# A change to a kernel

A Trainium2 kernel in raw Bass. Each change is traced through the code before it is run; then its result is given, and at the end why.

## The inputs

From the reference program:

~~~python
kernel_name = 'mk_vit_tower_cls_d2_tok_img512_r4_6244b1'
~~~

The reference program's inputs, by name, type and shape:

~~~text
x: float32 [32, 3, 64, 64]
cls_tok: float32 [1, 1, 128]
L0_tok_W: float32 [128, 768]
L0_tok_b: float32 [128]
L0_attn_wq: complex64 [8, 16, 16]
L0_attn_wk: complex64 [8, 16, 16]
L0_attn_wv: complex64 [8, 16, 16]
L0_attn_w1: complex64 [128, 128]
L0_attn_w2: complex64 [128, 128]
L0_attn_gn_scale: float32 [128]
L0_attn_gn_bias: float32 [128]
L0_ffn_gate_w: float32 [8, 128]
L0_ffn_gate_b: float32 [8]
L0_ffn_sw1: float32 [2, 512, 128]
L0_ffn_sb1: float32 [2, 512]
L0_ffn_sw2: float32 [2, 128, 512]
L0_ffn_sb2: float32 [2, 128]
L0_ffn_rw1: float32 [8, 512, 128]
L0_ffn_rb1: float32 [8, 512]
L0_ffn_rw2: float32 [8, 128, 512]
L0_ffn_rb2: float32 [8, 128]
L1_attn_w_qkv: float32 [128, 1536]
L1_attn_b_qkv: float32 [1536]
L1_attn_th1: float32 [8, 8]
L1_attn_th2: float32 [8, 8]
L1_attn_w_out: float32 [512, 128]
L1_attn_b_out: float32 [128]
L1_ffn_Wg: float32 [128, 32]
L1_ffn_W1: float32 [32, 128, 128]
L1_ffn_b1: float32 [32, 128]
L1_ffn_W2: float32 [32, 128, 128]
L1_ffn_b2: float32 [32, 128]
~~~

## The kernel

This version passes the check below. Parts that the changes do not touch are left out, as marked.

~~~python
from contextlib import ExitStack
import numpy as np
import concourse.bass as bass
from concourse import mybir
F32 = mybir.dt.float32
I32 = mybir.dt.int32
U32 = mybir.dt.uint32
F32R = mybir.dt.float32r
BF16 = mybir.dt.bfloat16
ALU = mybir.AluOpType
ACT = mybir.ActivationFunctionType
AX = mybir.AxisListType
B, S, D = 32, 17, 128
T = B * S
IMGS = 7
GT = IMGS * S
G = -(-T // GT)
KC = 6
H, E16 = 8, 16
EA, FF, FC = 10, 512, 4
NS = 2
ER = EA - NS
BS = 128
NB = (2 * T + ER * (BS - 1)) // BS
QUADS = NB // 4
REGION = 1024
REGION_BITS = 10
ROOMS = 64 * BS
RW = D + 4
SPARE = 16 * BS
RING = 3
WRING = 8
NX = 8
STEPS = 4
WIDE = FF + FC + FC * D
SHARED_BANKS = (6, 7, 6, 7, 6)
DH = 64
HALF = T // 2
HC = 4
EM = 32
CAP = int(np.ceil(1.25 * 2 * T / EM))
PAIRS = EM // 2
ROOM = 64
TAKEN = 48
WHOLE = 112
WHOLE_LAST = 64
STRIDE = 1024
PIECES = ((0, 2), (2, 8), (8, PAIRS))
LAST = G - 1
BY_POW = 2
FILLS = 32
ROUTER_BANK = (0, 1, 0, 1, 5)
TURN_BANK = (5, 0, 0, 0)
FILL_BANK = (7, None, 0, 2)
VG_BANKS = (5, 6, 7, 5, 6)
V_BANKS = (4, 7, 6, 3)
EPS = 1e-5
def rows(g):
    return min(GT, T - g * GT)
def cols(g):
    return slice(g * GT, g * GT + rows(g))
def build(nc, dram, out):
    with ExitStack() as ctx:
        def sb(name, shape, dt=F32):
            return ctx.enter_context(nc.sbuf_tensor(name, shape, dt))
        def sb_in(scope, name, shape, dt=F32):
            return scope.enter_context(nc.sbuf_tensor(name, shape, dt))
        def sem(name):
            return ctx.enter_context(nc.semaphore(name))
        ps = ctx.enter_context(nc.psum_tensor("ps", [128, 8, 512], F32))
# ... lines 71 to 85 left out
        ones_row = sb("ones_row", [NS, 128])
        b1_cols = sb("b1_cols", [128, NS * FC])
        b2_all = sb("b2_all", [128, ER, D])
        one = sb("one", [128, 1])
# ... lines 90 to 103 left out
        before = sb("before", [GT, GT], BF16)
# ... lines 105 to 151 left out
        with ExitStack() as experts0:
            w1_s = sb_in(experts0, "w1_s", [128, NS, FF])
            w2_s = sb_in(experts0, "w2_s", [128, NS, FC, D])
            w_ring = sb_in(experts0, "w_ring", [128, WRING, WIDE])
        m1 = sb("m1", [128, EM, D])
# ... lines 157 to 189 left out
        with ExitStack() as hidden0:
            hid_s = sb_in(hidden0, "hid_s", [128, NS, FC, T])
            xb = sb_in(hidden0, "xb", [128, NB, RW])
            xbT = sb_in(hidden0, "xbT", [128, NB, BS])
            hid_b = sb_in(hidden0, "hid_b", [128, RING, FC, BS])
            o_sb = sb_in(hidden0, "o_sb", [128, NB, D])
            o_tok = sb_in(hidden0, "o_tok", [GT, G, 2, D])
# ... lines 197 to 228 left out
        dve_step = sem("dve_step")
# ... lines 230 to 259 left out
        rooms_zero = sem("rooms_zero")
        picks_ready = sem("picks_ready")
        pick_marked = sem("pick_marked")
        first2_ready = sem("first2_ready")
# ... lines 264 to 288 left out
        up_done = sem("up_done")
# ... lines 290 to 331 left out
        rooms = nc.dram_tensor("rooms", (ROOMS, RW), F32).ap()
        rooms2 = nc.dram_tensor("rooms2", (EM * STRIDE, RW), F32).ap()
        o_rows = nc.dram_tensor("o_rows", (SPARE + 2 * T, D), F32).ap()
# ... lines 335 to 338 left out
        def whole(g):
            return WHOLE if g < LAST else WHOLE_LAST
        def pair_rows():
            return o_rows[SPARE:, :].rearrange("(t k) d -> t (k d)", k=2)
        def load_main(eng, tile, loaded_sem, g):
            n = whole(g)
            eng.dma_start(tile[0:n, g, :, :].rearrange("p k d -> p (k d)"),
                          pair_rows()[g * GT:g * GT + n]).then_inc(loaded_sem, 16)
        def load_rest(eng, tile, rest_sem):
            eng.dma_start(tile[WHOLE:GT, 0:LAST, :, :].rearrange("p g k d -> p g (k d)"),
                          pair_rows()[0:LAST * GT].rearrange("(g p) c -> p g c", p=GT)[WHOLE:GT]).then_inc(rest_sem, 16)
            eng.dma_start(tile[WHOLE_LAST:rows(LAST), LAST, :, :].rearrange("p k d -> p (k d)"),
                          pair_rows()[LAST * GT + WHOLE_LAST:T]).then_inc(rest_sem, 16)
        def here(eng, *names):
            for n in names:
                eng.wait_ge(loaded[n], landed[n])
        def halves(ap):
            return ap.rearrange("p (a n) -> p a n", a=2)
        @blk.sync
        def _(sp):
            def load(name, dst, src):
                sp.dma_start(dst, src).then_inc(loaded[name], 16)
# ... lines 361 to 438 left out
            def load(name, dst, src):
                pool.dma_start(dst, src).then_inc(loaded[name], 16)
# ... lines 441 to 458 left out
            def rstd(nth, groups=range(G)):
                for g in groups:
                    pool.wait_ge(var_ready, nth * G + g + 1)
                    nc.gpsimd.tensor_tensor(ln_rstd[:, g:g + 1], ln_var[:, g:g + 1], minus_half[:],
                                            ALU.pow).then_inc(rstd_ready, 1)
# ... lines 464 to 468 left out
            def gates(g):
                n = rows(g)
                pool.wait_ge(silu_ready, g + 1)
                nc.gpsimd.tensor_tensor(gate_s[0:n, g, :], gate[0:n, g, :], gn_scale[0:n, :],
                                        ALU.mult).then_inc(gates_ready, 1)
                nc.gpsimd.tensor_tensor(gate_o[0:n, g, :], gate[0:n, g, :], gn_bias[0:n, :],
                                        ALU.mult).then_inc(gates_ready, 1)
            def scatter(g):
                n = rows(g)
                pool.wait_ge(room_ready, (1, 3, 3, 5, 5)[g])
                pool.wait_ge(xm_ready, g + 1)
                for k in range(2):
                    nc.gpsimd.indirect_dma_start(
                        rooms[:], bass.IndirectOffsetOnAxis(ap=room[0:n, g, k:k + 1], axis=0),
                        xm[0:n, g, k, :], None).then_inc(scattered, 16)
            def spread_rows(b):
                pool.wait_ge(block_out, b + 1)
                nc.gpsimd.indirect_dma_start(
                    o_rows[:], bass.IndirectOffsetOnAxis(ap=result_row[:, b:b + 1], axis=0),
                    o_sb[:, b, :], None).then_inc(o_scattered, 16)
# ... lines 489 to 511 left out
            def scatter2(g):
                n = rows(g)
                pool.wait_ge(slot_ready, g + 1)
                pool.wait_ge(xn_ready, 3 * G + g + 1)
                for k in range(2):
                    if k == 1:
                        pool.wait_ge(xm_ready, G + g + 1)
                    nc.gpsimd.indirect_dma_start(
                        rooms2[:], bass.IndirectOffsetOnAxis(ap=slot[0:n, g, k:k + 1], axis=0),
                        xm[0:n, g, k, :], None).then_inc(scattered2, 16)
            def spread_rows2(j):
                past_ = ROOM + TAKEN
                pool.wait_ge(o2_ready, j + 1)
                nc.gpsimd.indirect_dma_start(
                    o_rows[:], bass.IndirectOffsetOnAxis(ap=result_row2[0:past_, j:j + 1], axis=0),
                    o2_sb[0:past_, j, :], None).then_inc(o2_scattered, 16)
# ... lines 528 to 534 left out
        def _(act):
            def turn_out(layer, groups=range(G)):
                for g in groups:
                    act.wait_ge(xn_turned, layer * G + g + 1)
                    nc.scalar.copy(xT[:, cols(g)], ps[:, TURN_BANK[layer] + g % 2, 0:rows(g)]).then_inc(xT_ready, 1)
# ... lines 540 to 551 left out
            def values_out0(g):
                n = rows(g)
                act.wait_ge(vg_done, g + 1)
                nc.scalar.copy(vg[0:n, g, :], ps[0:n, VG_BANKS[g], 0:2 * D + E16]).then_inc(vg_out, 1)
                nc.scalar.activation(gate[0:n, g, :], ps[0:n, VG_BANKS[g], 2 * D:3 * D],
                                     ACT.Silu).then_inc(silu_ready, 1)
            def heads_out(g):
                if g >= 2:
                    act.wait_ge(yc_done, g - 1)
                act.wait_ge(y_done, g + 1)
                nc.scalar.copy(yT_raw[:, g % 2, :, 0:rows(g)],
                               ps[:, 4, 0:2 * GT].rearrange("p (j n) -> p j n", j=2)[:, :, 0:rows(g)]
                               ).then_inc(yT_out, 1)
            def squares(g):
                n = rows(g)
                act.wait_ge(yc_done, g + 1)
                nc.scalar.activation(sq[0:n, g % 2, :, 0:E16], ps[0:n, 5, 0:D].rearrange("p (h e) -> p h e", h=H), ACT.Square,
                                     scale=E16 ** -0.5).then_inc(sq_ready, 1)
            def head_root(g):
                n = rows(g)
                act.wait_ge(gn_inv_ready, g + 1)
                own = slice(g * H, (g + 1) * H)
                nc.scalar.activation(gn_rstd[0:n, own], gn_inv[0:n, own], ACT.Sqrt).then_inc(grstd_ready, 1)
            def z_out(g):
                act.wait_ge(z_turned, g + 1)
                nc.scalar.copy(zT[:, cols(g)], ps[:, 6, 0:rows(g)]).then_inc(zT_ready, 1)
            def deviation(g, nth=1):
                act.wait_ge(aggr_ready, nth * G + g + 1)
                nc.scalar.activation(ln_std[:, g:g + 1], mv[:, g, 1:2], ACT.Sqrt, bias=eps_col[:, 0:1]).then_inc(std_ready, 1)
            def second_copy(g, nth=1):
                act.wait_ge(xn_ready, nth * G + g + 1)
                act.wait_ge(ids_ready, 1)
                nc.scalar.copy(xm[0:rows(g), g, 1, 0:D], xm[0:rows(g), g, 0, 0:D]).then_inc(xm_ready, 1)
            def tokens_out(g):
                turn_out(1, range(g, g + 1))
# ... lines 587 to 630 left out
            for e in range(NS):
                for c in range(FC):
                    act.wait_ge(up_done, e * FC + (c + 1))
                    nc.scalar.activation(halves(hid_s[:, e, c]), ps[:, 2 * (c % 2):2 * (c % 2) + 2, 0:HALF],
                                         ACT.Gelu, bias=b1_cols[:, e * FC + c:e * FC + c + 1]).then_inc(hid_ready, 1)
            act.wait_ge(top_shifted, 1)
            nc.scalar.activation(top_e[:], top_e[:], ACT.Exp).then_inc(top_exp, 1)
            nc.scalar.activation(warm[:], eps_col[0:1, 0:1], ACT.Gelu)
            for b in range(NB):
                act.wait_ge(block_up, b + 1)
                if b >= RING:
                    act.wait_ge(block_down, b - RING + 1)
                for c in range(FC):
                    nc.scalar.activation(hid_b[:, b % RING, c, :], ps[:, b % 2, c * BS:(c + 1) * BS], ACT.Gelu,
                                         bias=w_ring[:, b % WRING, FF + c:FF + c + 1]).then_inc(block_hid, 1)
# ... lines 646 to 654 left out
            def probs_out(g):
                bank = 5 if g < LAST else 2
                act.wait_ge(p_turned, g + 1)
                nc.scalar.copy(pT[:, g % 2, :, 0:rows(g)],
                               ps[0:HC * S, bank, 0:256].rearrange("p (c n) -> p c n", c=2)[:, :, 0:rows(g)]
                               ).then_inc(pT_ready, 1)
            def exponents(g):
                n = rows(g)
                act.wait_ge(mix_read, g + 1)
                nc.scalar.activation(sm_e[0:n, g % 2], sm_e[0:n, g % 2], ACT.Exp).then_inc(sme_ready, 1)
            def attn_out(g, p):
                n = rows(g)
                act.wait_ge(attn_turned, 2 * g + p + 1)
                nc.scalar.copy(attnT[0:n, g % 2, p, :, 0:n],
                               ps[0:n, 4 + 3 * p, 0:4 * GT].rearrange("p (c n) -> p c n", c=4)[:, :, 0:n]
                               ).then_inc(attnT_ready, 1)
            def attended_out(g):
                act.wait_ge(pv_done, g + 1)
                nc.scalar.copy(aoT[:, g % 2, :, 0:rows(g)],
                               ps[:, 3, 0:4 * GT].rearrange("p (c n) -> p c n", c=4)[:, :, 0:rows(g)]
                               ).then_inc(ao_ready, 1)
            def deviation3(g):
                act.wait_ge(aggr_ready, 3 * G + g + 1)
                nc.scalar.activation(ln_std[:, g:g + 1], mv[:, g, 1:2], ACT.Sqrt, bias=eps_col[:, 0:1]).then_inc(std_ready, 1)
            def router_out(g):
                act.wait_ge(xn_turned, 3 * G + g + 1)
                nc.scalar.copy(xT[:, cols(g)], ps[:, ROUTER_BANK[g], 0:rows(g)]).then_inc(xT_ready, 1)
# ... lines 682 to 723 left out
            def rectified(j):
                act.wait_ge(up2_done, j + 1)
                for half in range(2):
                    e = 2 * j + half
                    at = 2 * ROOM * half + ROOM * half
                    nc.scalar.activation(hid2[:, e, :], ps[:, 2 + j % 2, at:at + ROOM],
                                         ACT.Relu, bias=moe_b1[:, e:e + 1]).then_inc(hid2_ready, 1)
# ... lines 731 to 742 left out
        def _(dve):
            steps = [0]
            def step(ins):
                steps[0] += 1
                ins.then_inc(dve_step, 1)
                dve.wait_ge(dve_step, steps[0])
            def stats(nth, g):
                dve.wait_ge(h_joined, nth * G + g + 1)
                nc.vector.bn_stats(bn[:, g, :], h[:, g, :]).then_inc(stats_ready, 1)
            def aggregate(nth, g):
                dve.wait_ge(stats_ready, nth * G + g + 1)
                nc.vector.bn_aggr(mv[:, g, :], bn[:, g, :]).then_inc(aggr_ready, 1)
            def variance(nth, g):
                dve.wait_ge(aggr_ready, nth * G + g + 1)
                nc.vector.tensor_scalar(ln_var[:, g:g + 1], mv[:, g, 1:2], EPS, None,
                                        ALU.add).then_inc(var_ready, 1)
            def normalise(nth, g):
                dve.wait_ge(rstd_ready, max(nth - 1, 0) * G + g + 1)
                nc.vector.tensor_scalar(xn[:, g, :], h[:, g, :], mv[:, g, 0:1], ln_rstd[:, g:g + 1],
                                        ALU.subtract, ALU.mult).then_inc(xn_ready, 1)
            def layernorm(nth, join):
                for t in range(G + 4):
                    if t < G:
                        join(t).then_inc(h_joined, 1)
                    for late, piece in ((1, stats), (2, aggregate), (3, variance), (4, normalise)):
                        if 0 <= t - late < G:
                            piece(nth, t - late)
            nc.vector.memset(filler[:], 1.0).then_inc(filler_ready, 1)
            dve.wait_ge(zeroed, 1)
            def embedded(g):
                dve.wait_ge(embed_done, g + 1)
                return nc.vector.tensor_copy(h[0:rows(g), g, :], ps[0:rows(g), g, 0:D])
# ... lines 775 to 786 left out
            def decayed(g):
                n = rows(g)
                if g >= 2:
                    dve.wait_ge(y_done, g - 1)
                for r in range(4):
                    dve.wait_ge(s_done, 4 * g + r + 1)
                    src = ps[0:n, r, 0:4 * GT].rearrange("p (j a n) -> p j a n", j=2, a=2)[:, :, :, 0:n]
                    nc.vector.tensor_tensor(sd[0:n, g % 2, r, :, :, 0:n], src,
                                            decay[0:n, r, :, 0:n].unsqueeze(2).to_broadcast([n, 2, 2, n]),
                                            ALU.mult).then_inc(s_out, 1)
            def heads(ap):
                return ap.rearrange("p (h e) -> p h e", h=H)
            def head_var(g):
                n = rows(g)
                own = slice(g * H, (g + 1) * H)
                dve.wait_ge(sq_ready, g + 1)
                nc.vector.tensor_reduce(gn_var[0:n, own], sq[0:n, g % 2], AX.X, ALU.add).then_inc(gvar_ready, 1)
                dve.wait_ge(gates_ready, 2 * g + 2)
                nc.vector.tensor_tensor(z[0:n, g, :], ps[0:n, 5, 0:D], gate_s[0:n, g, :],
                                        ALU.mult).then_inc(yc_gated, 1)
                dve.wait_ge(gvar_ready, g + 1)
                nc.vector.reciprocal(gn_inv[0:n, own], gn_var[0:n, own]).then_inc(gn_inv_ready, 1)
            def scale_heads(g):
                n = rows(g)
                dve.wait_ge(yc_gated, g + 1)
                dve.wait_ge(grstd_ready, g + 1)
                nc.vector.tensor_tensor(heads(z[0:n, g, :]), heads(z[0:n, g, :]),
                                        gn_rstd[0:n, g * H:(g + 1) * H].unsqueeze(2).to_broadcast([n, H, E16]),
                                        ALU.mult).then_inc(z_scaled, 1)
            def retained(g):
                n = rows(g)
                dve.wait_ge(ret_done, g + 1)
                nc.vector.tensor_tensor(h[0:n, g, :], ps[0:n, 7, 0:D], h[0:n, g, :], ALU.add).then_inc(h_joined, 1)
            def root_inverse(g, nth=1):
                dve.wait_ge(std_ready, g + 1)
                nc.vector.reciprocal(ln_rstd[:, g:g + 1], ln_std[:, g:g + 1]).then_inc(var_ready, 1)
            def normalised(g, nth=1):
                n = rows(g)
                dve.wait_ge(var_ready, nth * G + g + 1)
                nc.vector.tensor_scalar(xm[0:n, g, 0, 0:D], h[0:n, g, :], mv[0:n, g, 0:1], ln_rstd[0:n, g:g + 1],
                                        ALU.subtract, ALU.mult).then_inc(xn_ready, 1)
            def pick(g):
                n = rows(g)
                dve.wait_ge(logits_done, g + 1)
                own = ps[0:n, 2 + g % 2, 0:ER]
                step(nc.vector.max(top8[0:n, g, :], own))
                nc.vector.max_index(top_i[0:n, g, :], top8[0:n, g, :], own).then_inc(picks_ready, 1)
            def mark(g, count):
                n = rows(g)
                own = slice(g, g + count)
                shape = [n, count, 2, ER]
                dve.wait_ge(picks_ready, g + count)
                nc.vector.tensor_tensor(first2[0:n, own], iota[0:n, 0:ER].unsqueeze(1).unsqueeze(1).to_broadcast(shape),
                                        top_i[0:n, own, 0:2].unsqueeze(3).to_broadcast(shape),
                                        ALU.is_equal).then_inc(pick_marked, count)
                dve.wait_ge(pick_marked, g + count)
                nc.vector.tensor_tensor(either[0:n, own], first2[0:n, own, 0, :], first2[0:n, own, 1, :],
                                        ALU.add).then_inc(first2_ready, count)
            def place(g, count):
                n = rows(g)
                dve.wait_ge(room_done, g + count)
                at = ps[0:n, 4, 0:count * ER].rearrange("p (g e) -> p g e", e=ER).unsqueeze(2).to_broadcast([n, count, 2, ER])
                step(nc.vector.tensor_tensor(room_of[0:n, 0:2 * count].rearrange("p (g k) e -> p g k e", k=2),
                                             first2[0:n, g:g + count], at, ALU.mult))
                with nc.allow_low_precision(reason="whole numbers below 2**24"):
                    nc.vector.tensor_reduce(room[0:n, g:g + count, :].rearrange("p g k -> p (g k)"), room_of[0:n, 0:2 * count],
                                            AX.X, ALU.add).then_inc(room_ready, count)
# ... lines 854 to 924 left out
            def turned_out(b):
                dve.wait_ge(xb_turned, b + 1)
                nc.vector.tensor_copy(xbT[:, b, :], ps[:, 2 + b % 2, 0:BS]).then_inc(xbT_ready, 1)
                nc.vector.tensor_tensor(result_row[:, b:b + 1], xb[:, b, D:D + 1].bitcast(U32), spare_row[:, b:b + 1], ALU.max)
            def shared_joined(g):
                n = rows(g)
                dve.wait_ge(shared_done, g + 1)
                nc.vector.tensor_tensor(h[0:n, g, :], ps[0:n, SHARED_BANKS[g], 0:D], h[0:n, g, :],
                                        ALU.add).then_inc(shared_added, 1)
            def block_biased(b):
                if b < ER:
                    bias = b2_all[:, b, :]
                else:
                    own = dve.value_load(block_of[0:1, b - ER:b - ER + 1], min_val=0, max_val=ER - 1)
                    bias = b2_all[:, bass.ds(own, 1), :].rearrange("p a d -> p (a d)")
                dve.wait_ge(block_down, b + 1)
                nc.vector.tensor_tensor(o_sb[:, b, :], ps[:, 4 + b % 2, 0:D], bias, ALU.add).then_inc(block_out, 1)
# ... lines 942 to 959 left out
            def experts_joined(g):
                n = rows(g)
                dve.wait_ge(o_loaded[g], 16)
                dve.wait_ge(o_rest_loaded, 32)
                dve.wait_ge(shared_added, g + 1)
                nc.vector.scalar_tensor_tensor(h[0:n, g, :], o_tok[0:n, g, 0, :], pair_w[0:n, g, 0:1], h[0:n, g, :],
                                               ALU.mult, ALU.add).then_inc(first_added, 1)
            def pair_joined(g):
                n = rows(g)
                dve.wait_ge(first_added, g + 1)
                nc.vector.scalar_tensor_tensor(h[0:n, g, :], o_tok[0:n, g, 1, :], pair_w[0:n, g, 1:2],
                                               h[0:n, g, :], ALU.mult, ALU.add).then_inc(h_joined, 1)
# ... lines 972 to 988 left out
            def values_out(g):
                n = rows(g)
                dve.wait_ge(v_done, g + 1)
                nc.vector.tensor_tensor(v1[0:n, g, :], ps[0:n, V_BANKS[g % 4], :], b_v[0:n, :],
                                        ALU.add).then_inc(v_out, 1)
            def mask_dots(g):
                n = rows(g)
                if g >= 2:
                    dve.wait_ge(mix_done, g - 1)
                for p in range(2):
                    dve.wait_ge(dots_done, 2 * g + p + 1)
                    src = ps[0:n, p, 0:4 * GT].rearrange("p (c n) -> p c n", c=4)[:, :, 0:n]
                    nc.vector.tensor_tensor(dots_m[0:n, g % 2, p, :, 0:n], src,
                                            block_scaled[0:n, 0:n].unsqueeze(1).to_broadcast([n, 4, n]),
                                            ALU.mult).then_inc(dots_out, 1)
            def softmaxed(g):
                n = rows(g)
                dve.wait_ge(mix_done, g + 1)
                mixed = ps[0:n, 2, 0:H * S].rearrange("p (h m) -> p h m", h=H)
                step(nc.vector.tensor_reduce(sm_max[0:n, g % 2], mixed, AX.X, ALU.max))
                nc.vector.tensor_tensor(sm_e[0:n, g % 2], mixed,
                                        sm_max[0:n, g % 2].unsqueeze(2).to_broadcast([n, H, S]),
                                        ALU.subtract).then_inc(mix_read, 1)
            def weights_sum(g):
                n = rows(g)
                dve.wait_ge(sme_ready, g + 1)
                step(nc.vector.tensor_reduce(sm_sum[0:n, g % 2], sm_e[0:n, g % 2], AX.X, ALU.add))
            def weights_divided(g):
                n = rows(g)
                step(nc.vector.reciprocal(sm_sum[0:n, g % 2], sm_sum[0:n, g % 2]))
                nc.vector.tensor_tensor(sm_p[0:n, g % 2], sm_e[0:n, g % 2],
                                        sm_sum[0:n, g % 2].unsqueeze(2).to_broadcast([n, H, S]),
                                        ALU.mult).then_inc(smp_ready, 1)
            def attended(g):
                n = rows(g)
                dve.wait_ge(proj1_done, g + 1)
                nc.vector.tensor_tensor(h[0:n, g, :], ps[0:n, 6, 0:D], h[0:n, g, :],
                                        ALU.add).then_inc(h_joined, 1)
                stats(3, g)
            def masked(g, p):
                n = rows(g)
                bank = 5 if g < LAST else 2
                dve.wait_ge(mix2_done, g + 1)
                if g >= 2:
                    dve.wait_ge(attn_turned, 2 * g - 2)
                src = ps[0:n, bank, 0:H * S].rearrange("p (h m) -> p h m", h=H)[:, 4 * p:4 * p + 4]
                nc.vector.tensor_tensor(
                    attn[0:n, g % 2, 4 * p:4 * p + 4, 0:n].rearrange("p h (b m) -> p h b m", m=S),
                    src.unsqueeze(2).to_broadcast([n, 4, n // S, S]),
                    block[0:n, 0:n].rearrange("p (b m) -> p b m", m=S).unsqueeze(1).to_broadcast(
                        [n, 4, n // S, S]), ALU.mult).then_inc(attn_ready, 1)
            def normalised3(g):
                n = rows(g)
                if g < BY_POW:
                    dve.wait_ge(rstd_ready, 2 * G + g + 1)
                else:
                    dve.wait_ge(std_ready, G + g - BY_POW + 1)
                    step(nc.vector.reciprocal(ln_rstd[:, g:g + 1], ln_std[:, g:g + 1]))
                nc.vector.tensor_scalar(xm[0:n, g, 0, 0:D], h[0:n, g, :], mv[0:n, g, 0:1], ln_rstd[0:n, g:g + 1],
                                        ALU.subtract, ALU.mult).then_inc(xn_ready, 1)
            def pick2(g):
                n = rows(g)
                dve.wait_ge(logits_done, G + g + 1)
                own = ps[0:n, ROUTER_BANK[g], GT:GT + EM]
                step(nc.vector.max(top8[0:n, g, :], own))
                nc.vector.max_index(top_i[0:n, g, :], top8[0:n, g, :], own).then_inc(picks_ready, 1)
            def mark2(g):
                n = rows(g)
                shape = [n, 2, EM]
                dve.wait_ge(picks_ready, G + g + 1)
                nc.vector.tensor_tensor(marks2[0:n, g], iota[0:n].unsqueeze(1).to_broadcast(shape),
                                        top_i[0:n, g, 0:2].unsqueeze(2).to_broadcast(shape),
                                        ALU.is_equal).then_inc(pick_marked, 1)
            def place2(g):
                n = rows(g)
                dve.wait_ge(rank2_done, g + 1)
                step(nc.vector.tensor_tensor(place_of[0:n], marks2[0:n, g],
                                             ps[0:n, ROUTER_BANK[g], GT + EM:GT + 2 * EM].unsqueeze(1).to_broadcast([n, 2, EM]),
                                             ALU.mult))
                with nc.allow_low_precision(reason="whole numbers below 2**24"):
                    nc.vector.tensor_reduce(slot[0:n, g, :], place_of[0:n], AX.X, ALU.add).then_inc(slot_ready, 1)
# ... lines 1070 to 1147 left out
            def slots_in(j):
                for p, (first, past_) in enumerate(PIECES):
                    if j == first:
                        dve.wait_ge(x2_loaded[p], 32)
                        nc.vector.tensor_tensor(
                            result_row2[:, first:past_], xb2[:, first:past_, D:D + 1].bitcast(U32).rearrange("p b a -> p (b a)"),
                            spare_row[:, first:past_], ALU.max)
                dve.wait_ge(x2_turned, j + 1)
                nc.vector.tensor_copy(x2T[:, j, :], ps[:, j % 2, 0:2 * ROOM]).then_inc(x2T_ready, 1)
            def pair_biased(j):
                dve.wait_ge(down2_done, j + 1)
                nc.vector.tensor_tensor(o2_sb[:, j, :], ps[:, 4 + j % 2, 0:D], moe_b2[:, j, :], ALU.add).then_inc(o2_ready, 1)
# ... lines 1160 to 1165 left out
            def first_pair(g):
                n = rows(g)
                dve.wait_ge(o2_loaded[g], 16)
                dve.wait_ge(o2_rest_loaded, 32)
                nc.vector.scalar_tensor_tensor(h[0:n, g, :], o2_tok[0:n, g, 0, :], pair_w2[0:n, g, 0:1], h[0:n, g, :],
                                               ALU.mult, ALU.add).then_inc(first_paired, 1)
# ... lines 1172 to 1180 left out
        def _(pe):
            def mm(out_, lhsT, rhs, first=True, last=True):
                return nc.tensor.matmul(out_, lhsT, rhs, start=first, stop=last)
# ... lines 1184 to 1196 left out
            def turn_tokens(layer, groups=range(G), between=None):
                turn(xn_ready, [layer * G + g + 1 for g in range(G)], xn, xn_turned, (xT_ready, layer * G),
                     bank=TURN_BANK[layer], banks=2, groups=groups, between=between, fill_bank=FILL_BANK[layer])
            def fill(count, bank):
                for _ in range(count):
                    mm(ps[:, bank, :], filler[:, 0:128], filler[:])
            pe.wait_ge(filler_ready, 1)
            fill(6, 7)
            here(pe, "patch_w")
            for c in range(KC - 1):
                pe.wait_ge(patches_loaded[c], 16)
                for g in range(G):
                    mm(ps[0:rows(g), g, 0:D], patchesT[:, c, cols(g)], patch_w[:, c, :], c == 0, False)
            here(pe, "embed_ind", "embed_rows")
            pe.wait_ge(patches_loaded[KC - 1], 16)
            for g in range(G):
                n = rows(g)
                mm(ps[0:n, g, 0:D], patchesT[:, KC - 1, cols(g)], patch_w[:, KC - 1, :], False, False)
                mm(ps[0:n, g, 0:D], embed_ind[:, 0:n], embed_rows[:], False, True).then_inc(embed_done, 1)
            here(pe, "ident")
            fill(4, 7)
            turn_tokens(0)
            here(pe, "w_proj")
            pe.wait_ge(xT_ready, G)
            for u in range(6):
                if u >= 2:
                    pe.wait_ge(q_out if u % 2 else proj_out, u // 2)
                for a in range(2):
                    last = mm(ps[:, 2 * (u % 2) + a, 0:HALF], w_proj[:, u, :], xT[:, a * HALF:(a + 1) * HALF])
                last.then_inc(proj_done, 1)
            here(pe, "w_vg")
            def values_gates(g):
                if g >= 3:
                    pe.wait_ge(silu_ready, g - 2)
                mm(ps[0:rows(g), VG_BANKS[g], 0:3 * D], xT[:, cols(g)], w_vg[:]).then_inc(vg_done, 1)
            def scores(g):
                n = rows(g)
                for r in range(4):
                    own = slice(32 * r, 32 * r + 32)
                    if g >= 1:
                        pe.wait_ge(s_out, 4 * (g - 1) + r + 1)
                    for j in range(2):
                        dst = ps[0:n, r, 0:4 * GT].rearrange("p (j a n) -> p j a n", j=2, a=2)[:, j, :, 0:n]
                        last = mm(dst, kT[own, j, cols(g)], qT0[own, j, :, cols(g)])
                    last.then_inc(s_done, 1)
            def retain(g):
                n = rows(g)
                pe.wait_ge(vg_out, g + 1)
                pe.wait_ge(s_out, 4 * g + 4)
                if g >= 1:
                    pe.wait_ge(yT_out, g)
                for j in range(2):
                    for a in range(2):
                        for r in range(4):
                            at = a * D + (4 * j + r) * E16
                            last = mm(ps[32 * r:32 * r + 32, 4, j * GT:j * GT + n],
                                      vg[0:n, g, at:at + 32], sd[0:n, g % 2, r, j, a, 0:n], a == 0, a == 1)
                last.then_inc(y_done, 1)
            def centre(g):
                n = rows(g)
                pe.wait_ge(yT_out, g + 1)
                if g == 0:
                    here(pe, "centre_w")
                    pe.wait_ge(silu_ready, 4)
                else:
                    pe.wait_ge(yc_gated, g)
                for j in range(2):
                    last = mm(ps[0:n, 5, j * (D // 2):(j + 1) * (D // 2)], yT_raw[:, g % 2, j, 0:n], centre_w[:])
                last.then_inc(yc_done, 1)
            def turn_z(g):
                n = rows(g)
                pe.wait_ge(gates_ready, 2 * g + 2)
                if g == 0:
                    pe.wait_ge(silu_ready, G)
                else:
                    pe.wait_ge(zT_ready, g)
                mm(ps[0:D, 6, 0:n], gate_o[0:n, g, :], ident[0:n, 0:n], True, False)
                pe.wait_ge(z_scaled, g + 1)
                mm(ps[0:D, 6, 0:n], z[0:n, g, :], ident[0:n, 0:n], False, True).then_inc(z_turned, 1)
            def turn_x(g):
                n = rows(g)
                pe.wait_ge(xn_ready, G + g + 1)
                if g >= 2:
                    pe.wait_ge(xT_ready, G + g - 1)
                elif g == 0:
                    pe.wait_ge(s_out, 4 * G)
                nc.tensor.transpose(ps[0:D, g % 2, 0:n], xm[0:n, g, 0, 0:D], ident[0:n, 0:n]).then_inc(xn_turned, 1)
            def retention_out(g):
                n = rows(g)
                pe.wait_ge(zT_ready, g + 1)
                if g == 0:
                    here(pe, "w_ret_out")
                else:
                    pe.wait_ge(h_joined, G + g)
                mm(ps[0:n, 7, 0:D], zT[:, cols(g)], w_ret_out[:]).then_inc(ret_done, 1)
            def first_logits(g):
                if g >= 2:
                    pe.wait_ge(picks_ready, g - 1)
                dst = ps[0:rows(g), 2 + g % 2, 0:ER]
                mm(dst, ones_row[0:1, 0:rows(g)], gate_b[:], True, False)
                pe.wait_ge(xT_ready, G + g + 1)
                mm(dst, xT[:, cols(g)], gate_w[:], False, True).then_inc(logits_done, 1)
            def rooms_of(g, count):
                n = rows(g)
                pe.wait_ge(yT_out, G)
                if g >= 1:
                    pe.wait_ge(room_ready, g)
                pe.wait_ge(first2_ready, g + count)
                for own in range(g, g + count):
                    dst = ps[0:n, 4, (own - g) * ER:(own - g + 1) * ER]
                    mm(dst, ones[0:1, 0:n], room_base[:, 0:ER], True, False)
                    for f in range(own):
                        mm(dst, ones[:, 0:n], either[:, f, :], False, False)
                    last = mm(dst, before[0:n, 0:n], either[0:n, own, :], False, True)
                last.then_inc(room_done, count)
            def counts():
                for f in range(G):
                    n = rows(f)
                    last = mm(ps[0:GT, 5, 0:ER], ones[0:n, :], either[0:n, f, :], f == 0, f == G - 1)
                last.then_inc(counts_done, 1)
            values_gates(0)
            pe.wait_ge(proj_out, 3)
            pe.wait_ge(q_out, 3)
            scores(0)
            values_gates(1)
            values_gates(2)
            scores(1)
            values_gates(3)
            retain(0)
            scores(2)
            values_gates(4)
            retain(1)
            centre(0)
            scores(3)
            retain(2)
            centre(1)
            scores(4)
            retain(3)
            turn_z(0)
            centre(2)
            retention_out(0)
            retain(4)
            turn_z(1)
            centre(3)
            retention_out(1)
            turn_z(2)
            centre(4)
            here(pe, "gate_w", "gate_b", "before", "ones", "room_base")
            pe.wait_ge(zeroed, 1)
            turn_x(0)
            retention_out(2)
            turn_z(3)
            first_logits(0)
            retention_out(3)
            turn_x(1)
            turn_z(4)
            first_logits(1)
            retention_out(4)
            turn_x(2)
            rooms_of(0, 1)
            first_logits(2)
            turn_x(3)
            rooms_of(1, 2)
            first_logits(3)
            turn_x(4)
            first_logits(4)
            def shared_up(e, c):
                if e or c >= 2:
                    pe.wait_ge(hid_ready, e * FC + (c - 1))
                for a in range(2):
                    last = mm(ps[:, 2 * (c % 2) + a, 0:HALF], w1_s[:, e, c * 128:(c + 1) * 128],
                              xT[:, a * HALF:(a + 1) * HALF])
                last.then_inc(up_done, 1)
            def shared_down(g):
                n = rows(g)
                dst = ps[0:n, SHARED_BANKS[g], 0:D]
                if g >= 2:
                    pe.wait_ge(shared_added, g - 1)
                for e in range(NS):
                    for c in range(FC):
                        last = mm(dst, hid_s[:, e, c, cols(g)], w2_s[:, e, c, :], e == 0 and c == 0,
                                  e == NS - 1 and c == FC - 1)
                last.then_inc(shared_done, 1)
            def turn_block(b):
                pe.wait_ge(xb_loaded[b % ER], 16 * (b // ER + 1))
                if b >= 2:
                    pe.wait_ge(xbT_ready, b - 1)
                nc.tensor.transpose(ps[:, 2 + b % 2, 0:BS], xb[:, b, 0:D], ident[:]).then_inc(xb_turned, 1)
            def block_ups(b):
                pe.wait_ge(xbT_ready, b + 1)
                pe.wait_ge(w_landed[b % WRING], 16 * (b // WRING + 1))
                if b >= 2:
                    pe.wait_ge(block_hid, FC * (b - 1))
                for c in range(FC):
                    last = mm(ps[:, b % 2, c * BS:(c + 1) * BS],
                              w_ring[:, b % WRING, c * 128:(c + 1) * 128],
                              xbT[:, b, :])
                last.then_inc(block_up, 1)
            def block_downs(b):
                pe.wait_ge(block_hid, FC * (b + 1))
                if b >= 2:
                    pe.wait_ge(block_out, b - 1)
                for c in range(FC):
                    last = mm(ps[:, 4 + b % 2, 0:D], hid_b[:, b % RING, c, :],
                              w_ring[:, b % WRING, FF + FC + c * D:FF + FC + (c + 1) * D], c == 0, c == FC - 1)
                last.then_inc(block_down, 1)
            pe.wait_ge(xT_ready, 2 * G)
            pe.wait_ge(shared_loaded, 32)
            shared_up(0, 0)
            rooms_of(3, 2)
            counts()
            for c in range(1, FC):
                shared_up(0, c)
            for c in range(FC):
                shared_up(1, c)
            pe.wait_ge(hid_ready, NS * FC)
            pe.wait_ge(tables_ready, 1)
            turn_block(0)
            turn_block(1)
            turn_block(2)
            block_ups(0)
            for b in range(NB):
                if b + 1 < NB:
                    block_ups(b + 1)
                if b + 3 < NB:
                    turn_block(b + 3)
                block_downs(b)
            for g in range(G):
                shared_down(g)
            def values(g):
                if g >= len(V_BANKS):
                    pe.wait_ge(v_out, g - len(V_BANKS) + 1)
                mm(ps[0:rows(g), V_BANKS[g % 4], :], xT[:, cols(g)], w_qkv[:, 2 * H * DH:]).then_inc(v_done, 1)
            here(pe, "w_qkv", "w_out")
            pe.wait_ge(shared_added, G)
            for g in range(G):
                turn(xn_ready, [2 * G + f + 1 for f in range(G)], xn, xn_turned, (xT_ready, 2 * G),
                     bank=TURN_BANK[2], groups=(g,))
                if 1 <= g < 4:
                    pe.wait_ge(xT_ready, 2 * G + g)
                    values(g - 1)
            pe.wait_ge(xT_ready, 3 * G)
            for u in range(8):
                if u >= 2:
                    pe.wait_ge(qk_out, u - 1)
                for a in range(2):
                    last = mm(ps[:, 2 * (u % 2) + a, 0:HALF], w_qkv[:, u * 128:(u + 1) * 128],
                              xT[:, a * HALF:(a + 1) * HALF])
                last.then_inc(qk_done, 1)
            pe.wait_ge(qk_out, 8)
            pe.wait_ge(mixw_ready, 2)
            def dots(g):
                n = rows(g)
                if g >= 1:
                    pe.wait_ge(dots_out, 2 * g)
                for c in range(4):
                    for p in range(2):
                        last = mm(ps[0:n, p, c * GT:c * GT + n], k1T[64 * p:64 * p + 64, c, cols(g)],
                                  qT[64 * p:64 * p + 64, c, cols(g)])
                        if c == 3:
                            last.then_inc(dots_done, 1)
            def mix(g):
                n = rows(g)
                pe.wait_ge(dots_out, 2 * g + 2)
                if g >= 1:
                    pe.wait_ge(mix_read, g)
                for hh in range(H):
                    last = mm(ps[0:n, 2, 0:H * S], dots_m[0:n, g % 2, hh % 2, hh // 2, 0:n],
                              mix_w[0:n, hh].rearrange("p g m -> p (g m)"), hh == 0, hh == H - 1)
                last.then_inc(mix_done, 1)
            def turn_probs(g):
                n = rows(g)
                bank = 5 if g < LAST else 2
                pe.wait_ge(smp_ready, g + 1)
                if 1 <= g < LAST:
                    pe.wait_ge(attn_ready, 2 * g)
                flat = sm_p[0:n, g % 2].rearrange("p h m -> p (h m)")
                for c in range(2):
                    last = nc.tensor.transpose(ps[0:HC * S, bank, c * 128:c * 128 + n],
                                               flat[:, c * HC * S:(c + 1) * HC * S], ident[0:n, 0:n])
                last.then_inc(p_turned, 1)
            def mix2(g):
                n = rows(g)
                bank = 5 if g < LAST else 2
                pe.wait_ge(pT_ready, g + 1)
                for c in range(2):
                    last = mm(ps[0:n, bank, 0:H * S], pT[:, g % 2, c, 0:n],
                              mix2_w[:, c].rearrange("p h m -> p (h m)"), c == 0, c == 1)
                last.then_inc(mix2_done, 1)
            def turn_attn(g, p):
                n = rows(g)
                pe.wait_ge(attn_ready, 2 * g + p + 1)
                if g >= 1:
                    pe.wait_ge(attnT_ready, 2 * g + p - 1)
                elif p == 0:
                    pe.wait_ge(v_out, G)
                for i in range(4):
                    last = nc.tensor.transpose(ps[0:n, 4 + 3 * p, i * GT:i * GT + n],
                                               attn[0:n, g % 2, 4 * p + i, 0:n], ident[0:n, 0:n])
                last.then_inc(attn_turned, 1)
            def attend(g):
                n = rows(g)
                pe.wait_ge(attnT_ready, 2 * g + 2)
                if g >= 1:
                    pe.wait_ge(ao_ready, g)
                for hh in range(H):
                    last = mm(ps[64 * (hh % 2):64 * (hh % 2) + 64, 3, (hh // 2) * GT:(hh // 2) * GT + n],
                              v1[0:n, g, hh * DH:(hh + 1) * DH], attnT[0:n, g % 2, hh // 4, hh % 4, 0:n])
                last.then_inc(pv_done, 1)
            def project(g):
                n = rows(g)
                pe.wait_ge(ao_ready, g + 1)
                if g >= 1:
                    pe.wait_ge(h_joined, 3 * G + g)
                for c in range(4):
                    last = mm(ps[0:n, 6, 0:D], aoT[:, g % 2, c, 0:n], w_out[:, c, :], c == 0, c == 3)
                last.then_inc(proj1_done, 1)
            def router_turn(g):
                n = rows(g)
                pe.wait_ge(xn_ready, 3 * G + g + 1)
                if g < 2:
                    pe.wait_ge(dots_out, 2 * G)
                elif g < LAST:
                    pe.wait_ge(slot_ready, g - 1)
                else:
                    pe.wait_ge(attn_ready, 2 * LAST)
                nc.tensor.transpose(ps[0:D, ROUTER_BANK[g], 0:n], xm[0:n, g, 0, 0:D], ident[0:n, 0:n]).then_inc(xn_turned, 1)
            def router_logits(g):
                if g == 0:
                    here(pe, "router_w")
                pe.wait_ge(xT_ready, 3 * G + g + 1)
                mm(ps[0:rows(g), ROUTER_BANK[g], GT:GT + EM], xT[:, cols(g)], router_w[:]).then_inc(logits_done, 1)
            def slot_ranks(g):
                n = rows(g)
                dst = ps[0:n, ROUTER_BANK[g], GT + EM:GT + 2 * EM]
                pe.wait_ge(picks_ready, G + g + 1)
                mm(dst, ones[0:1, 0:n], room_base[:, ER:], True, False)
                for f in range(g):
                    for k in range(2):
                        mm(dst, ones[:, 0:n], marks2[:, f, k, :], False, False)
                pe.wait_ge(pick_marked, G + g + 1)
                for k in range(2):
                    last = mm(dst, before[0:n, 0:n], marks2[0:n, g, k, :], False, k == 1)
                last.then_inc(rank2_done, 1)
            dots(0)
            dots(1)
            mix(0)
            values(3)
            values(4)
            mix(1)
            turn_probs(0)
            dots(2)
            mix2(0)
            mix(2)
            turn_probs(1)
            turn_attn(0, 0)
            turn_attn(0, 1)
            dots(3)
            mix2(1)
            attend(0)
            mix(3)
            turn_probs(2)
            project(0)
            turn_attn(1, 0)
            turn_attn(1, 1)
            dots(4)
            mix2(2)
            attend(1)
            mix(4)
            router_turn(0)
            project(1)
            turn_attn(2, 0)
            router_logits(0)
            turn_probs(3)
            turn_attn(2, 1)
            mix2(3)
            slot_ranks(0)
            attend(2)
            turn_attn(3, 0)
            turn_probs(4)
            project(2)
            router_turn(1)
            turn_attn(3, 1)
            router_logits(1)
            mix2(4)
            attend(3)
            router_turn(2)
            slot_ranks(1)
            turn_attn(4, 0)
            router_logits(2)
            turn_attn(4, 1)
            project(3)
            attend(4)
            slot_ranks(2)
            project(4)
            router_turn(3)
            router_logits(3)
            slot_ranks(3)
            router_turn(4)
            router_logits(4)
            slot_ranks(4)
            here(pe, "m1", "m2")
            pe.wait_ge(h_joined, 4 * G)
            fill(FILLS, 6)
            def pair_turned(j):
                for p, (first, past_) in enumerate(PIECES):
                    if j == first:
                        pe.wait_ge(x2_loaded[p], 32)
                if j >= 2:
                    pe.wait_ge(x2T_ready, j - 1)
                nc.tensor.transpose(ps[:, j % 2, 0:2 * ROOM], xb2[:, j, 0:D], ident[:]).then_inc(x2_turned, 1)
            def pair_up(j):
                pe.wait_ge(x2T_ready, j + 1)
                if j >= 2:
                    pe.wait_ge(hid2_ready, 2 * (j - 1))
                for half in range(2):
                    last = mm(ps[:, 2 + j % 2, 2 * ROOM * half:2 * ROOM * (half + 1)], m1[:, 2 * j + half, :], x2T[:, j, :])
                last.then_inc(up2_done, 1)
            def pair_down(j):
                pe.wait_ge(hid2_ready, 2 * (j + 1))
                if j >= 2:
                    pe.wait_ge(o2_ready, j - 1)
                for half in range(2):
                    last = mm(ps[ROOM * half:ROOM * (half + 1), 4 + j % 2, 0:D], hid2[:, 2 * j + half, :], m2[:, 2 * j + half, :])
                last.then_inc(down2_done, 1)
# ... lines 1622 to 1630 left out
def lay_out(i):
# ... lines 1632 to 1642 left out
    def parts(w):
        return w.view(f).reshape(*w.shape, 2)
# ... lines 1645 to 1681 left out
    a["w1_s"] = i["L0_ffn_sw1"].transpose(2, 0, 1)
    a["w2_s"] = i["L0_ffn_sw2"].reshape(NS, D, FC, 128).transpose(3, 0, 2, 1)
    a["b1_cols"] = i["L0_ffn_sb1"].reshape(NS * FC, 128).T
    a["w_routed"] = np.concatenate(
        [i["L0_ffn_rw1"].transpose(2, 0, 1), i["L0_ffn_rb1"].reshape(ER, FC, 128).transpose(2, 0, 1),
         i["L0_ffn_rw2"].reshape(ER, D, FC, 128).transpose(3, 0, 2, 1).reshape(128, ER, FC * D)], axis=2)
    a["b2_all"] = i["L0_ffn_rb2"].reshape(ER * D)
    a["sb2_all"] = i["L0_ffn_sb2"].reshape(-1)
# ... lines 1690 to 1707 left out
def kernel(**inputs):
    import concourse.bacc as bacc
    from concourse.bass_utils import run_bass_kernel_spmd
    arrays = lay_out({k: np.ascontiguousarray(v) for k, v in inputs.items()})
    nc = bacc.Bacc("TRN2", target_bir_lowering=False, num_devices=1)
    dram = {k: nc.dram_tensor("in_" + k, v.shape, mybir.dt.from_np(v.dtype), kind="ExternalInput").ap()
            for k, v in arrays.items()}
    out = nc.dram_tensor("out_h", (T, D), F32, kind="ExternalOutput").ap()
    build(nc, dram, out)
    r = run_bass_kernel_spmd(nc, [{"in_" + k: v for k, v in arrays.items()}], core_ids=[0])
    return r.results[0]["out_h"].reshape(B, S, D)
~~~

## The check

Each version is built for the chip and then run in the instruction-level simulator with its race detector on. The run must end, and the outputs must be finite and agree with the reference within bounds. A version can fail by a data race, a semaphore race, a deadlock, NaN or inf, wrong values, a read of memory that it has not written, or a refusal by the build. The simulator fills memory that was never written with NaN and refuses most reads of bytes that still belong to an earlier tile.

## Change 1, to the kernel above

~~~diff
--- before.py
+++ after.py
@@ -1402,11 +1402,11 @@
                 last.then_inc(block_down, 1)
             pe.wait_ge(xT_ready, 2 * G)
             pe.wait_ge(shared_loaded, 32)
-            shared_up(0, 0)
+            for c in range(3):
+                shared_up(0, c)
             rooms_of(3, 2)
             counts()
-            for c in range(1, FC):
-                shared_up(0, c)
+            shared_up(0, 3)
             for c in range(FC):
                 shared_up(1, c)
             pe.wait_ge(hid_ready, NS * FC)
~~~

### Trace

1. The diff has one hunk in the PE program.
   - `shared_up(0, 0)` becomes `for c in range(3): shared_up(0, c)`, so (0,1) and (0,2) now sit in front of `rooms_of(3, 2)` and `counts()`.
   - `for c in range(1, FC)` shrinks to `shared_up(0, 3)` behind them.
   - Touched: PSUM banks 0 to 3 through `2 * (c % 2) + a`, semaphores `up_done` and `hid_ready`, and their position relative to `first2_ready`, `room_done` and `counts_done`. No shape or buffer changes.

2. Constants: T = 544, HALF = 272, GT = 119, G = 5, ER = 8, FC = 4. `shared_up(0, 0)` writes banks 0 and 1, (0,1) banks 2 and 3, (0,2) banks 0 and 1, (0,3) banks 2 and 3, each over columns 0:272 on 128 partitions.

3. Does the `up_done` count still fit ACT? ACT waits `up_done` at `e * FC + (c + 1)`. PE still increments in the order (0,0), (0,1), (0,2), (0,3), then (1,0). The values 1 to 8 keep their meaning. This closes.

4. Can `shared_up(0, 2)` hang? It waits `hid_ready` >= 1, which the Gelu for e=0, c=0 raises after `up_done` >= 1. That value comes from (0,0), which precedes it on PE. ACT's statements before the Gelu loop are partly left out, so whether one of them needs `room_done` or `counts_done` is not printed. The printed helpers for this stage (`tokens_out`, `second_copy`, `deviation`) wait on `xn_turned`, `xn_ready`, `ids_ready` and `aggr_ready`. Nothing printed makes a cycle.

5. Are banks 0 and 1 free for (0,2)? The `hid_ready` wait of 1 means the Gelu has finished reading both. Banks 0 and 1 also held `turn_x` outputs, and `xT_ready` >= 2G = 10 covers their copies. This closes.

6. Are banks 2 and 3 free for (0,1)? Their previous contents are router logits: `dst = ps[0:rows(g), 2 + g % 2, 0:ER]`. g=0, 2, 4 use bank 2 and g=1, 3 use bank 3. The last two tenants are g=3 (bank 3, rows 0:119, columns 0:8) and g=4 (bank 2, rows 0:68, columns 0:8). DVE reads them in `pick(g)`, with `nc.vector.max(top8..., own)` and then `nc.vector.max_index(..., own)`, the latter incrementing `picks_ready`.

7. The waits PE has passed on those reads: `first_logits(2)` waits `picks_ready` 1, `first_logits(3)` waits 2, `first_logits(4)` waits 3. Thus picks 0, 1 and 2 are known done; picks 3 and 4 are not.

8. After `first_logits(4)` PE waits `xT_ready` >= 10 and `shared_loaded` >= 32. The fifth transposed copy was already waited for inside `first_logits(4)`, before its last matmul, so the first wait says nothing of picks 3 and 4. `shared_loaded` is named as the arrival of the shared weights; its issuing lines are left out, and no printed line ties it to a pick. Inside `shared_up(0, 1)` the guard `if e or c >= 2` is false, so it waits for nothing.

9. In the old order, `rooms_of(3, 2)` came before (0,1) and waited `first2_ready` >= 5. `mark` raises that after `picks_ready` >= `g + count` = 5, so both logits tiles had been read. The change puts (0,1) ahead of that wait, and the order it supplied is lost.

10. The timing for g=4: its `pick` begins only at `logits_done` >= 5, raised by the matmul of `first_logits(4)`. PE then has only the two matmuls of (0,0) before (0,1) writes bank 2 columns 0:272. DVE must run `max`, a semaphore round trip, and `max_index` on `ps[0:68, 2, 0:8]`. For g=3 the same holds on bank 3. The Trainium skill's page on PSUM states that a TensorE write and a VectorE read of one bank and quadrant at once is a collision, and that the hardware does not arbitrate. The writes also overlap the very bytes read, so an unlucky read would also pick wrong experts.

11. Remaining places: `rooms_of(3, 2)` writes bank 4 and `counts` bank 5, which (0,1) and (0,2) do not touch. `shared_up(0, 3)` waits `hid_ready` >= 2, so the Gelu of (0,1) has released banks 2 and 3, and it sits behind `first2_ready` 5. These close.

12. Weighing: one fault stands, the unordered PE write of banks 2 and 3 against DVE's reads in `pick(3)` and `pick(4)`. Wrong picks would be its consequence, but the race detector should meet the unordered accesses first. A hang rests only on unseen lines. The forecast is a data race in PSUM.

Verdict before the run: it fails with a data race (chance of passing: 4 in 100).

### Result

The version failed with a data race.

~~~text
PsumBankConflict: PSUM bank conflict (core 0): PE WRITE(ps) and the earlier DVE READ(ps) both use PSUM bank 3, partitions 0-31, and nothing orders them: the earlier instruction is DVE instruction #110 and engine PE is only synchronized with DVE instructions through #106.
Prior Instruction I-1247 : DVE MaxIndex wait:S[dve_step]>=6 out=[dt.uint32@top_i_set+24:[[40, 119], [1, 8]]] in=[dt.float32@top8_set+24:[[40, 119], [1, 8]], dt.float32@ps_set+1536:[[4096, 119], [1, 8]]]  update:S[picks_ready]++1
Current Instruction I-2290 :  PE Matmult out=[dt.float32@ps_set+1536:[[4096, 128], [1, 272]]] in=[dt.float32@xT_set+272:[[544, 128], [1, 272]], dt.float32@w1_s_set+128:[[1024, 128], [1, 128]]] start_tensor_calc=True stop_tensor_calc=True tile_size=(128, 128) tile_position=(0, 0)  update:S[up_done]++1
~~~

## Trying a fix

Step 9 found this fault. `w1_s_set+128` with `xT_set+272` is `shared_up(0, 1)`, `a` = 1, writing bank 3. `top8_set+24` is the MaxIndex of `pick(3)`, DVE #110, while PE is synchronized only through #106. PE needs `picks_ready` at `G` before that write, covering `pick(4)` on bank 2 too.

~~~diff
--- before.py
+++ after.py
@@ -1404,4 +1404,6 @@
             pe.wait_ge(shared_loaded, 32)
             for c in range(3):
+                if c == 1:
+                    pe.wait_ge(picks_ready, G)
                 shared_up(0, c)
             rooms_of(3, 2)
~~~

The fifth `picks_ready` increment comes from the MaxIndex of `pick(4)`, behind every earlier pick, so both logits banks are read before `shared_up(0, 1)`. Its producer needs only `logits_done` 5, already issued by PE, and `first2_ready` 5 required the same picks before. The later increments come from `pick2`, long after this wait. The remaining risk is `hid_ready` 1 ahead of `rooms_of(3, 2)`: left-out ACT lines could need a room first. That seems unlikely. Chance of passing: 90 in 100.

The patched version passed the check.

The pass confirms that ordering (0,1) behind all five picks removes the conflict, and that the early (0,2) does not hang here; it was not run on a chip. The patch cures the fault: the order is real, and the write of bank 2 needs the fifth pick. It gives up any overlap of (0,1) with `pick(3)` and `pick(4)`. "needs only `logits_done` 5" is too narrow: `pick(4)` also waits on `dve_step` and follows DVE's earlier, partly left-out work.

## Why change 1 failed

The rule that decides the case is on the Trainium skill's PSUM page and in the message: two engines must be ordered per bank and quadrant, whichever bytes they touch. Before the change the protection was indirect: the `first2_ready` wait of 5 inside `rooms_of(3, 2)`. That page says the chip does not arbitrate collisions and returns wrong data, so a chip can be harmed where the timing overlaps (not run).

The trace in hindsight. Steps 7 to 9 decided it. Step 10 is false in "For g=3 the same holds": pick 3 starts at `logits_done` 4, and before the bank 3 write PE still issues `turn_x(4)`, both matmuls of `first_logits(4)`, both of (0,0) and the first of (0,1). The missing order is unaffected. The result names bank 3; bank 2 with `pick(4)` lacks the same wait by the printed lines, though no run named it, and the patched version orders it too. Step 4's hang doubt rested on left-out ACT lines; the failing run stopped at the conflict, while the patched version, which keeps the early (0,2), ended. Step 9 leans on `mark` calls that are left out.

To carry over. When matmuls are moved ahead of another block on PE, list the waits that block held and check whether any of them was the only proof that another engine had finished reading or writing the PSUM banks that the moved matmuls write.
